# A change to a kernel

A Trainium2 kernel in raw Bass. Each change is traced through the code before it is run; then its result is given, and at the end why.

## The inputs

From the reference program:

~~~python
kernel_name = 'mk_prb_d1_jaxref_r4_b26716'
_drawn_inputs = setup_inputs
def setup_inputs(seed: int=0):
    np.random.seed(seed)
    _w = jnp.asarray
    def _L0_attn_setup():
        import jax, jax.numpy as jnp
        import numpy as np
        import math
        D_MODEL = 512
        NUM_HEADS = 16
        HEAD_DIM = D_MODEL // NUM_HEADS
        key = jax.random.key(seed)
        k_x, k_wqkv, k_bqkv, k_wo, k_bo = jax.random.split(key, 5)
        B, S = (2, 512)
        scale = 1.0 / math.sqrt(D_MODEL)
        return {'x': jax.random.normal(k_x, (B, S, D_MODEL), dtype=jnp.float32), 'w_qkv': jax.random.normal(k_wqkv, (3 * D_MODEL, D_MODEL), dtype=jnp.float32) * scale, 'b_qkv': jax.random.normal(k_bqkv, (3 * D_MODEL,), dtype=jnp.float32) * 0.01, 'w_out': jax.random.normal(k_wo, (D_MODEL, D_MODEL), dtype=jnp.float32) * scale, 'b_out': jax.random.normal(k_bo, (D_MODEL,), dtype=jnp.float32) * 0.01}
    _L0_attn_in = _L0_attn_setup()
    def _L0_ffn_setup():
        import jax, jax.numpy as jnp
        import numpy as np
        HIDDEN = 512
        INTER = 1408
        B, S = (2, 512)
        def _ternary(key, shape):
            return jax.random.randint(key, shape, -1, 2).astype(jnp.float32)
        key = jax.random.key(seed)
        ks = jax.random.split(key, 7)
        x = jax.random.normal(ks[0], (B, S, HIDDEN), dtype=jnp.float32)
        gate_w = _ternary(ks[1], (INTER, HIDDEN))
        up_w = _ternary(ks[2], (INTER, HIDDEN))
        down_w = _ternary(ks[3], (HIDDEN, INTER))
        gate_s = jax.random.uniform(ks[4], (INTER,), minval=0.01, maxval=0.1, dtype=jnp.float32)
        up_s = jax.random.uniform(ks[5], (INTER,), minval=0.01, maxval=0.1, dtype=jnp.float32)
        down_s = jax.random.uniform(ks[6], (HIDDEN,), minval=0.01, maxval=0.1, dtype=jnp.float32)
        return {'x': x, 'gate_w': gate_w, 'up_w': up_w, 'down_w': down_w, 'gate_s': gate_s, 'up_s': up_s, 'down_s': down_s}
    _L0_ffn_in = _L0_ffn_setup()
    _d = {'L0_attn_x': _L0_attn_in['x'], 'L0_attn_w_qkv': _L0_attn_in['w_qkv'], 'L0_attn_b_qkv': _L0_attn_in['b_qkv'], 'L0_attn_w_out': _L0_attn_in['w_out'], 'L0_attn_b_out': _L0_attn_in['b_out'], 'L0_ffn_gate_w': _L0_ffn_in['gate_w'], 'L0_ffn_up_w': _L0_ffn_in['up_w'], 'L0_ffn_down_w': _L0_ffn_in['down_w'], 'L0_ffn_gate_s': _L0_ffn_in['gate_s'], 'L0_ffn_up_s': _L0_ffn_in['up_s'], 'L0_ffn_down_s': _L0_ffn_in['down_s']}
    _x0 = _d['L0_attn_x']
    _d['L0_attn_x'] = jax.random.normal(jax.random.fold_in(jax.random.key(seed), 1), (16, 512, 512), dtype=_x0.dtype)
    del _x0
    return _d
def setup_inputs(seed=0):
    import zlib
    import numpy as np
    out = dict(_drawn_inputs(seed))
    spreads = {}
    factors = {'L0_attn_b_qkv': 8.0, 'L0_attn_b_out': 8.0}
    for name, (base, spread) in spreads.items():
        noise = np.random.default_rng([zlib.crc32(name.encode()), seed]).standard_normal(out[name].shape)
        drawn = base * np.exp(spread * noise) if base else spread * noise
        out[name] = jnp.asarray(drawn.astype(out[name].dtype))
    for name, factor in factors.items():
        out[name] = (out[name] * factor).astype(out[name].dtype)
    return out
~~~

## The kernel

This version passes the check below. Parts that the changes do not touch are left out, as marked.

~~~python
from contextlib import ExitStack
import concourse.bass as bass
from concourse import mybir
ACT = mybir.ActivationFunctionType
ALU = mybir.AluOpType
AX = mybir.AxisListType
F32 = mybir.dt.float32
F16 = mybir.dt.float16
I32 = mybir.dt.int32
D = 512
S = 512
NG = 4
HPG = 4
INTER = 1408
NI = INTER // 128
EPS = 1e-5
XS = 2.0 ** 11
WS = 2.0 ** 13
QS = 2.0 ** 4
PS = 2.0 ** 15
HS = 2.0 ** 4
MASK = -1.0e30
U = 10
NSB = 4
NHT = 14
NSTAT = 8
class Waits:
    def __init__(self, eng):
        self.eng = eng
        self.seen = {}
    def wait_ge(self, sem, value):
        if value > self.seen.get(sem.name, 0):
            self.eng.wait_ge(sem, value)
            self.seen[sem.name] = value
def fused_block(nc, x, w_qkv, b_qkv, w_out, b_out, gate, up, down, gate_s, up_s, down_s, out):
    B = x.shape[0]
    args = (B, x, w_qkv, b_qkv, w_out, b_out, gate, up, down, gate_s, up_s, down_s, out)
    with ExitStack() as ctx:
        flag = fast_path(nc, ctx, *args)
        general = nc.values_load(flag[0:1, 0:1], min_val=0, max_val=3)
    with nc.If(general > 0), ExitStack() as ctx:
        general_path(nc, ctx, *args)
    nc.end_ifs()
def segs(u):
    p, k = divmod(u, 5)
    if k < 2:
        return [(2 * p + k, 3, 0)]
    if k < 4:
        return [(2 * p + k - 2, 2, 0), (2 * p + k - 2, 0, 384)]
    return [(2 * p, 1, 0), (2 * p + 1, 1, 256)]
def fast_path(nc, ctx, B, x, w_qkv, b_qkv, w_out, b_out, gate, up, down, gate_s, up_s, down_s, out):
    sb = lambda name, shape, dt: ctx.enter_context(nc.sbuf_tensor(name, shape, dt))
    sem = lambda name: ctx.enter_context(nc.semaphore(name))
    NGRP = 4 * B
    NU = U * NGRP
    NF = 2 * NI * B
# ... lines 57 to 66 left out
    def carve(n):
        parts[0] += n
        return small[:, parts[0] - n:parts[0]]
# ... lines 70 to 74 left out
    flag, flag_i = fl[0:1, 0:4], fl[0:1, 4:5].bitcast(I32)
# ... lines 76 to 79 left out
    qkp = [sb(f"qkp{i}", [128, 4, 512], F16) for i in range(2)]
# ... lines 81 to 86 left out
    x0 = [ht[:, NHT - 8 + 2 * t:NHT - 6 + 2 * t].rearrange("p a b c -> p (a b c)").bitcast(F32) for t in range(4)]
    att = sb("att", [128, 2, 4, 512], F16)
    res = [sb(f"res{i}", [128, 512], F32) for i in range(4)]
    dtmp = sb("dtmp", [128, 512], F32)
    xin = [sb(f"xin{i}", [128, 512], F32) for i in range(2)]
    xs32 = sb("xs32", [128, 512], F32)
    xhl = [sb(f"xhl{i}", [128, 2, 512], F16) for i in range(2)]
    bank = [ctx.enter_context(nc.psum_tensor(f"bank{i}", [128, 512], F32)) for i in range(8)]
    s_s, s_qk, s_v, s_av, s_o, s_gu, s_dn, s_oe, s_flag = (sem("s_" + n) for n in ("s", "qk", "v", "av", "o", "gu", "dn", "oe", "flag"))
    a_exp, a_hi, a_q32, a_vh, a_a32, a_ft, a_xh, a_w, a_wo, a_ms = (sem("a_" + n) for n in ("exp", "hi", "q32", "vh", "a32", "ft", "xh", "w", "wo", "ms"))
    v_max, v_rc, v_rec, v_lo, v_fa, v_fh, v_vl, v_oy, v_dd = (sem("v_" + n) for n in ("max", "rc", "rec", "lo", "fa", "fh", "vl", "oy", "dd"))
    v_bn, v_bna, v_var, v_xs, v_xl, v_w, v_wo, v_peak, v_most, v_chk, v_end = (
        sem("v_" + n) for n in ("bn", "bna", "var", "xs", "xl", "w", "wo", "peak", "most", "chk", "end"))
    p_qh, p_ql, p_ah, p_al, p_hh, p_fl, p_res, p_dy = (sem("p_" + n) for n in ("qh", "ql", "ah", "al", "hh", "fl", "res", "dy"))
    p_rs, p_xh, p_w, p_ne, p_set = (sem("p_" + n) for n in ("rs", "xh", "w", "ne", "set"))
    d_small = [sem(f"d_small{i}") for i in range(5)]
    d_w = [sem(f"d_w{i}") for i in range(15)]
    d_x0 = [sem(f"d_x0{i}") for i in range(4)]
    d_xin = [sem(f"d_xin{i}") for i in range(2)]
    d_xT = [sem(f"d_xT{i}") for i in range(4)]
    d_stk = [sem(f"d_stk{i}") for i in range(4)]
    d_pt = [sem(f"d_pt{i}") for i in range(4)]
    d_res = [sem(f"d_res{i}") for i in range(4)]
    d_last = sem("d_last")
    d_y = [sem(f"d_y{i}") for i in range(4)]
    F_WIN = ((2, 2, 4, 5), (0, 2, 4, 5, 8), (0, 2, 4, 5, 7, 8), (0, 0, 2, 3, 4, 5, 8))
    F_FIRST = 1
    f_at = {}
    f = F_FIRST
    for n in range(NU):
        G, k = divmod(n, U)
        for where in (2, 4, 5, 7, 8, 9) if G == 0 else F_WIN[G % 4]:
            if k == where and f < NF:
                f_at[n] = f_at.get(n, ()) + (f,)
                f += 1
    assert f == NF
    AV_K, QK_K = 4, (3, 6)
    v_at, o_at, d_at = {}, {}, {}
    for b in range(B):
        if b == 0:
            v_at[0] = (0, 1, 0)
            v_at[1] = (0, 1, 1)
        else:
            v_at[40 * b] = (b, 0, 0)
            v_at[40 * b + 1] = (b, 0, 1)
            v_at[40 * b + 17] = (b, 1, 0)
            v_at[40 * b + 29] = (b, 1, 1)
        for t, k in enumerate((19, 21, 37, 39)):
            d_at[40 * b + k] = (b, t)
        if b < B - 1:
            for t, k in enumerate((47, 48, 49, 51)):
                o_at[40 * b + k] = (b, t)
    av_at = {U * (G + 1) + AV_K: G for G in range(NGRP)}
    qk_at = {U * G + (1 if G % 4 == 3 and c == 0 else QK_K[c]): (G + 2, c) for G in range(NGRP - 2) for c in range(2)}
    norm_at = {}
    for b in range(1, B):
        for t in range(4):
            norm_at[40 * b - 40 + 4 * t + (3 if b == 1 else 0)] = (b, t)
    ffn_names = [(name, k) for k in range(NI) for name in ("wg", "wu", "wd")]
    check_at = {40 * (1 + c // 4) + (18, 22, 26, 30)[c % 4]: c for c in range(3 * NI)}
# ... lines 147 to 160 left out
    LAST = NU + 6
    early_bank = [bank[i] for i in (4, 5, 0, 1)]
    job_bank, job_free, drained = {}, {}, []
    def job(name, drain, value):
        j = len(drained)
        job_bank[name] = bank[6 + j % 2]
        job_free[name] = drained[j - 2] if j > 1 else None
        drained.append((drain, value))
    job(("v", 0, 0, 0), v_vl, 1)
    job(("qk", 0, 0), a_q32, 1)
    job(("qk", 0, 1), a_q32, 2)
    job(("v", 0, 0, 1), v_vl, 2)
    job(("qk", 1, 0), a_q32, 3)
    job(("qk", 1, 1), a_q32, 4)
    for n in range(NU + U):
        if n in d_at:
            job(("d", *d_at[n]), v_dd, 4 * d_at[n][0] + d_at[n][1] + 1)
        if n in av_at:
            job(("av", av_at[n]), a_a32, av_at[n] + 1)
        if n in qk_at:
# ... lines 181 to 184 left out
        if n in o_at:
            job(("o", *o_at[n]), v_oy, 4 * o_at[n][0] + o_at[n][1] + 1)
    pair = lambda t, i: t[:, 2 * i:2 * i + 2, :].rearrange("p a b -> p (a b)").bitcast(F32)
    stage = [(res[i][:, :], 16 + i) for i in range(4)]
    stage += [(pair(att[:, i // 2], i % 2), 15) for i in range(4)]
    stage += [(pair(xnT[1], i), 8) for i in range(4)]
    stage += [(x0[2], 15), (x0[3], 20), (dtmp[:, :], 20)]
    flat = lambda w: w.rearrange("p a b -> p (a b)")
    chunks, w_slot = [], []
    def qkv_chunk(n, m):
        chunks.append(("split", ("wqkv", m), w_qkv[m], flat(wqkv[:, 0, m]), flat(wqkv[:, 1, m])))
        w_slot.append(n)
    def gate_up_chunks(n, i):
        chunks.append(("act", ("wg", i), gate[i], flat(wg[:, i]), None))
        chunks.append(("pool", ("wu", i), up[i], flat(wu[:, i]), None))
        w_slot.extend((n, n))
    def down_chunk(n, i):
        chunks.append(("pool" if i % 2 else "act", ("wd", i), down[i], wd[:, i], None))
        w_slot.append(n)
    for m in (8, 9, 0, 4, 1, 5, 10, 11):
        qkv_chunk(-1, m)
    gate_up_chunks(-1, 0)
    qkv_chunk(-1, 2)
    qkv_chunk(-1, 6)
    for n, i in ((-1, 1), (1, 2), (2, 3), (4, 4), (5, 5), (6, 6), (8, 7)):
        gate_up_chunks(n, i)
    qkv_chunk(9, 3)
    gate_up_chunks(10, 8)
    down_chunk(10, 0)
    qkv_chunk(11, 7)
    gate_up_chunks(12, 9)
    down_chunk(12, 1)
    gate_up_chunks(13, 10)
    for n, i in ((13, 2), (13, 3), (14, 4), (14, 5), (15, 6), (15, 7), (16, 8), (16, 9), (18, 10)):
        down_chunk(n, i)
    W_FIRST, W_EARLY = w_slot.index(1), 18
    NCH = len(chunks)
    slot_of, before = [], []
    for n in range(NCH):
        last = lambda i: max([m for m in range(n) if slot_of[m] == i], default=-1)
        free = [i for i in range(len(stage)) if stage[i][1] > w_slot[n] and (n >= 12 or i < 12)]
        slot_of.append(min(free, key=lambda i: (last(i), i)))
        before.append(last(slot_of[n]))
    turn_of = [slot_of[:n].count(slot_of[n]) for n in range(NCH)]
    slot_last = [max(n for n in range(NCH) if slot_of[n] == i) for i in range(len(stage))]
    stage = [buf for buf, n in stage]
    w_load = [max([w_slot[n] - 4, 0] + [w_slot[before[n]] + 1] * (before[n] >= 0)) for n in range(NCH)]
    on_act = [sum(c[0] != "pool" for c in chunks[:n + 1]) for n in range(NCH)]
    on_pool = [sum(c[0] == "pool" for c in chunks[:n + 1]) for n in range(NCH)]
    lows = [sum(c[0] == "split" for c in chunks[:n + 1]) for n in range(NCH)]
    finished = [{"split": (v_w, lows[n]), "act": (a_w, on_act[n]), "pool": (p_w, on_pool[n])}[c[0]] for n, c in enumerate(chunks)]
    ready = {c[1]: finished[n] for n, c in enumerate(chunks)}
    for k in range(4):
        ready["wout", k] = (v_wo, k + 1)
    def xn_waits(w, b, tiles=(0, 1, 2, 3)):
        for t in tiles:
            w.wait_ge(d_xT[t], 16 * (b + 1))
    def tensor_program(eng):
        w = Waits(eng)
        mm = lambda o, lhs, rhs, start, stop, **k: eng.matmul(o, lhs, rhs, start=start, stop=stop, skip_group_check=True, **k)
        def scores(n):
            G, u = divmod(n, U)
            st, bk = stk[G % 2], bank[n % NSB]
            w.wait_ge(d_stk[2 * (G % 2) + u // 5], 96 * (G // 2 + 1))
            w.wait_ge(v_lo, n - NSB + 1)
            for j, qt, off in segs(u):
                W = 128 * (qt + 1)
                i = mm(bk[:, off:off + W], st[:, j, 0, 128 * qt:128 * qt + 128], st[:, j, 1, 0:W], True, True)
            i.then_inc(s_s, 1)
        def job_bank_free(name):
            if job_free[name]:
                w.wait_ge(*job_free[name])
            return job_bank[name]
        def qk(G, c):
            b, g = divmod(G, 4)
            m, xt = g + 4 * c, xnT[b % 2]
            w.wait_ge(*ready["wqkv", m])
            xn_waits(w, b)
            bk = job_bank_free(("qk", G, c))
            for kt in range(4):
                for wp, xp in ((0, 0), (0, 1), (1, 0)):
                    i = mm(bk[:, :], wqkv[:, wp, m, kt], xt[:, 4 * xp + kt], kt == 0 and not wp and not xp, kt == 3 and wp == 1)
            i.then_inc(s_qk, 1)
        def v(b, hf, tp):
            xt = xnT[b % 2]
            w.wait_ge(*ready["wqkv", 8 + 2 * hf])
            w.wait_ge(*ready["wqkv", 9 + 2 * hf])
            xn_waits(w, b, (2 * tp, 2 * tp + 1))
            bk = job_bank_free(("v", b, hf, tp))
            for tl in range(2):
                for kt in range(4):
                    for wp, xp in ((0, 0), (1, 0), (0, 1)):
                        i = mm(bk[:, 256 * tl:256 * tl + 256], xt[:, 4 * xp + kt, 128 * (2 * tp + tl):128 * (2 * tp + tl) + 128],
                               wqkv[:, wp, 8 + 2 * hf:10 + 2 * hf, kt], kt == 0 and not wp and not xp, kt == 3 and xp == 1)
            i.then_inc(s_v, 1)
        def av(G):
            b, g = divmod(G, 4)
            for qt in range(4):
                w.wait_ge(d_pt[qt], 16 * (2 * G + 2))
            w.wait_ge(v_vl, 4 * b + 2 * (g // 2) + 2)
            bk = job_bank_free(("av", G))
# ... lines 286 to 294 left out
        def out_products(bk, t, lo, hi):
            prods = [(kt, ap, wp) for kt in range(4) for ap, wp in ((0, 0), (0, 1), (1, 0))]
            for kt, ap, wp in prods[lo:hi]:
                i = mm(bk[:, :], att[:, ap, kt, 128 * t:128 * t + 128], wout[:, wp, kt], kt == 0 and not ap and not wp, kt == 3 and ap == 1)
            return i
        def o(b, t):
            for k in range(4):
                w.wait_ge(*ready["wout", k])
            w.wait_ge(p_al, 4 * b + 4)
            bk = job_bank_free(("o", b, t))
            out_products(bk, t, 0, 12).then_inc(s_o, 1)
        def gate_up(f):
            b, c = divmod(f, 2 * NI)
            hf, k = divmod(c, NI)
            xt, bk = xnT[b % 2], bank[4 + f % 2]
            w.wait_ge(*ready["wg", k])
            w.wait_ge(*ready["wu", k])
            xn_waits(w, b)
            w.wait_ge(v_fh, f - 1)
            for z, wt in enumerate((wg, wu)):
                for kt in range(4):
                    for xp in range(2):
                        i = mm(bk[:, 256 * z:256 * z + 256], wt[:, k, kt], xt[:, 4 * xp + kt, 256 * hf:256 * hf + 256],
                               kt == 0 and xp == 0, kt == 3 and xp == 1)
            i.then_inc(s_gu, 1)
        def down_product(b, t):
            f0 = 22 * b + 11 * (t // 2)
            for k in range(NI):
                w.wait_ge(*ready["wd", k])
            w.wait_ge(p_fl, f0 + NI)
            bk = job_bank_free(("d", b, t))
            for k in range(NI):
                for pp in range(2):
                    i = mm(bk[:, :], ht[:, (f0 + k) % NHT, pp, 128 * (t % 2):128 * (t % 2) + 128], wd[:, k],
                           k == 0 and pp == 0, k == NI - 1 and pp == 1)
            i.then_inc(s_dn, 1)
        v(0, 0, 0)
        qk(0, 0)
        qk(0, 1)
        v(0, 0, 1)
        qk(1, 0)
        qk(1, 1)
        for f in range(F_FIRST):
            gate_up(f)
        for n in range(LAST):
            if n < NU:
                scores(n)
            if NU <= n < NU + 4:
                t = n - NU
                w.wait_ge(p_al, 4 * B - 1)
                w.wait_ge(v_fh, NF)
                if t >= 2:
                    w.wait_ge(v_lo, NU - 5 + t)
                out_products(early_bank[t], t, 0, 9).then_inc(s_oe, 1)
            if n in d_at:
                down_product(*d_at[n])
# ... lines 351 to 354 left out
            if n in v_at:
                v(*v_at[n])
            if n in o_at:
                o(*o_at[n])
            for f in f_at.get(n, ()):
                gate_up(f)
        w.wait_ge(s_oe, 4)
        w.wait_ge(p_al, 4 * B)
        for t in range(4):
            out_products(early_bank[t], t, 9, 12).then_inc(s_o, 1)
        w.wait_ge(v_chk, 1)
        w.wait_ge(v_lo, NU)
        eng.matmul(bank[3][0:1, 0:3], ones[:, :], flag_p[:, 0:3], start=True, stop=True).then_inc(s_flag, 1)
    def scalar_program(eng):
        w = Waits(eng)
        def weight(n):
            kind, key, src, hi, lo = chunks[n]
            if kind != "pool":
                w.wait_ge(d_w[slot_of[n]], 16 * (turn_of[n] + 1))
                eng.activation(hi, stage[slot_of[n]], ACT.Copy, scale=WS if kind == "split" else 1.0).then_inc(a_w, 1)
        def wout_high(k):
            w.wait_ge(d_xin[k % 2], 16 * xin_turn["wout", k])
            eng.activation(wout[:, 0, k], xin[k % 2][:, :], ACT.Copy, scale=WS).then_inc(a_wo, 1)
        def count_misses(c):
            w.wait_ge(p_ne, c + 1)
            eng.activation(xin[c % 2][:, :], xin[c % 2][:, :], ACT.Abs, accum_out=miss[:, c:c + 1]).then_inc(a_ms, 1)
        def tanh(f):
            k = f % NI
            w.wait_ge(p_set, 7)
            w.wait_ge(v_fh, f - 2)
            w.wait_ge(s_gu, f + 1)
            eng.activation(ft[f % 3][:, :], bank[4 + f % 2][:, 0:256], ACT.Tanh, scale=gsh[:, k:k + 1]).then_inc(a_ft, 1)
        def drain_qk(G, c):
            m = G % 4 + 4 * c
            w.wait_ge(p_set, 7)
            w.wait_ge(p_ql, 2 * G + c)
            w.wait_ge(s_qk, 2 * G + c + 1)
            eng.activation(q32[1][:, :], job_bank["qk", G, c][:, :], ACT.Identity, bias=bq[:, m:m + 1],
                           scale=QS / (XS * WS)).then_inc(a_q32, 1)
        def drain_av(G):
            g = G % 4
            w.wait_ge(p_al, G)
            w.wait_ge(s_av, G + 1)
            eng.activation(q32[0][:, :], job_bank["av", G][:, :], ACT.Identity, bias=bq[:, 8 + g:9 + g], scale=1.0 / PS).then_inc(a_a32, 1)
        def v_high(b, hf, tp):
            psum = job_bank["v", b, hf, tp][:, :].rearrange("p (a f) -> p a f", a=2)
            if b:
                w.wait_ge(s_av, 4 * (b - 1) + 2 * hf + 2)
            w.wait_ge(s_v, 4 * b + 2 * hf + tp + 1)
            eng.activation(vv[:, 0, 2 * tp:2 * tp + 2, 256 * hf:256 * hf + 256], psum, ACT.Copy, scale=QS / (XS * WS)).then_inc(a_vh, 1)
        def high(n):
# ... lines 406 to 410 left out
            for j, qt, off in segs(u):
                w.wait_ge(d_pt[qt], 16 * (2 * G + j // 2))
            w.wait_ge(v_rec, n // 2 + 1)
            for k, (j, qt, off) in enumerate(segs(u)):
# ... lines 415 to 417 left out
        def exponent(n):
            pb = bank[n % NSB]
            w.wait_ge(v_max, n + 1)
            for k, (j, qt, off) in enumerate(segs(n % U)):
                c, W = 2 * (n % NSTAT) + k, 128 * (qt + 1)
                i = eng.activation(pb[:, off:off + W], pb[:, off:off + W], ACT.Exp, bias=st_m[:, c:c + 1], scale=-1.0,
                                   accum_out=st_s[:, c:c + 1])
            i.then_inc(a_exp, 1)
        for t in range(4):
            hl = xhl[t][:, 0] if t < 2 else phl[3][:, t - 2, 0]
            w.wait_ge(v_xs, t + 1)
            eng.activation(hl, x0[t], ACT.Copy).then_inc(a_xh, 1)
            weight(t)
        for n in range(4, 7):
            weight(n)
        v_high(0, 0, 0)
        weight(7)
        drain_qk(0, 0)
        for n in range(8, 11):
            weight(n)
        drain_qk(0, 1)
        weight(11)
        v_high(0, 0, 1)
        for n in range(12, W_FIRST):
            weight(n)
        drain_qk(1, 0)
        drain_qk(1, 1)
        for f in range(F_FIRST):
            tanh(f)
        for n in range(LAST):
            for f in f_at.get(n - 1, ()):
                tanh(f)
            if n - 1 in qk_at:
                drain_qk(*qk_at[n - 1])
            if n - 1 in v_at:
# ... lines 453 to 466 left out
    def vector_program(eng):
        w = Waits(eng)
        def weight_low(n):
            kind, key, src, hi, lo = chunks[n]
            if kind == "split":
                w.wait_ge(a_w, on_act[n])
                eng.scalar_tensor_tensor(lo, stage[slot_of[n]], WS, hi, ALU.mult, ALU.subtract).then_inc(v_w, 1)
        def wout_low(k):
            w.wait_ge(a_wo, k + 1)
            eng.scalar_tensor_tensor(wout[:, 1, k], xin[k % 2][:, :], WS, wout[:, 0, k], ALU.mult, ALU.subtract).then_inc(v_wo, 1)
        def statistics(i, t, xi):
            st = lst[t]
            eng.bn_stats(st[:, 0:6], xi).then_inc(v_bn, 1)
            w.wait_ge(v_bn, i + 1)
            eng.bn_aggr(st[:, 6:8], st[:, 0:6]).then_inc(v_bna, 1)
            w.wait_ge(v_bna, i + 1)
            eng.tensor_scalar(st[:, 5:6], st[:, 7:8], EPS, 1.0 / (XS * XS), op0=ALU.add, op1=ALU.mult).then_inc(v_var, 1)
        def scaled(i, t, xs, xi):
            st = lst[t]
            w.wait_ge(v_xl, i if i > 4 else 0)
            w.wait_ge(p_rs, i + 1)
            eng.tensor_scalar(xs, xi, st[:, 6:7], st[:, 8:9], op0=ALU.subtract, op1=ALU.mult).then_inc(v_xs, 1)
        def reciprocals(n):
            c0 = 2 * (n % NSTAT)
            if n == 0:
                w.wait_ge(p_set, 3)
            w.wait_ge(a_exp, n + 2)
            eng.reciprocal(st_r[:, c0:c0 + 4], st_s[:, c0:c0 + 4]).then_inc(v_rc, 1)
            w.wait_ge(v_rc, n // 2 + 1)
            eng.tensor_scalar(st_r[:, c0:c0 + 4], st_r[:, c0:c0 + 4], PS, None, op0=ALU.mult).then_inc(v_rec, 1)
        def maximum(n):
            bk = bank[n % NSB]
            if n == 0:
                w.wait_ge(p_set, 2)
            w.wait_ge(s_s, n + 1)
            for k, (j, qt, off) in enumerate(segs(n % U)):
                c, W = 2 * (n % NSTAT) + k, 128 * (qt + 1)
                i = eng.tensor_tensor_reduce(
                    out=bk[:, off:off + W], in0=bk[:, off:off + W], in1=mask[:, 512 - W:512],
                    scale=-(32.0 ** -0.5) / (QS * QS), scalar=3.0e38, op0=ALU.add, op1=ALU.min, accum_out=st_m[:, c:c + 1])
            i.then_inc(v_max, 1)
        def low(n):
            pb = bank[n % NSB]
            w.wait_ge(a_hi, n + 1)
            for k, (j, qt, off) in enumerate(segs(n % U)):
                c, W = 2 * (n % NSTAT) + k, 128 * (qt + 1)
                i = eng.scalar_tensor_tensor(phl[qt][:, j % 2, 1], pb[:, off:off + W], st_r[:, c:c + 1], phl[qt][:, j % 2, 0],
                                             ALU.mult, ALU.subtract)
            i.then_inc(v_lo, 1)
        def hidden(f):
            k = f % NI
            tt, hh, bk = ft[f % 3], fh[f % 3], bank[4 + f % 2]
            w.wait_ge(a_ft, f + 1)
            eng.scalar_tensor_tensor(tt[:, :], tt[:, :], 1.0, bk[:, 0:256], ALU.add, ALU.mult).then_inc(v_fa, 1)
            w.wait_ge(p_set, 8)
            w.wait_ge(p_fl, f - 2)
            w.wait_ge(v_fa, f + 1)
            eng.scalar_tensor_tensor(hh[:, :], bk[:, 256:512], cis[:, k:k + 1], tt[:, :], ALU.mult, ALU.mult).then_inc(v_fh, 1)
        def v_low(b, hf, tp):
            psum = job_bank["v", b, hf, tp][:, :].rearrange("p (a f) -> p a f", a=2)
            part = lambda p: vv[:, p, 2 * tp:2 * tp + 2, 256 * hf:256 * hf + 256]
            w.wait_ge(a_vh, 4 * b + 2 * hf + tp + 1)
            eng.scalar_tensor_tensor(part(1), psum, QS / (XS * WS), part(0), ALU.mult, ALU.subtract).then_inc(v_vl, 1)
        def out_add(b, t):
            bk = job_bank["o", b, t] if b < B - 1 else early_bank[t]
            w.wait_ge(p_dy, 4 * b + t + 1)
            w.wait_ge(s_o, 4 * b + t + 1)
            eng.scalar_tensor_tensor(res[t][:, :], bk[:, :], 1.0 / (QS * WS), res[t][:, :], ALU.mult, ALU.add).then_inc(v_oy, 1)
        def down_scale(b, t):
            w.wait_ge(p_set, 9)
            w.wait_ge(*finished[slot_last[14]])
            w.wait_ge(p_dy, 4 * b + t)
            w.wait_ge(s_dn, 4 * b + t + 1)
            eng.tensor_tensor(dtmp[:, :], job_bank["d", b, t][:, :], dsc[:, :], ALU.mult).then_inc(v_dd, 1)
        def check_most(i):
            if i < 16:
                src = flat(wqkv[:, 0, i]) if i < 12 else wout[:, 0, i - 12]
                w.wait_ge(*ready[("wqkv", i) if i < 12 else ("wout", i - 12)])
            else:
                src = (bq[:, :], cis[:, :], dsc[:, :])[i - 16]
            eng.tensor_reduce(most[:, i:i + 1], src, AX.X, ALU.max, apply_absolute_value=True).then_inc(v_most, 1)
        def check_peak(c):
            name, k = ffn_names[c]
            w.wait_ge(*ready[name, k])
            src = {"wg": flat(wg[:, k]), "wu": flat(wu[:, k]), "wd": wd[:, k]}[name]
            eng.tensor_reduce(peak[:, c:c + 1], src, AX.X, ALU.max, apply_absolute_value=True).then_inc(v_peak, 1)
        def check_end():
            col = lambda a, b=None: most[:, a:(b or a + 1)]
            w.wait_ge(v_xs, 4 * B)
            w.wait_ge(v_most, 19)
            w.wait_ge(v_peak, 3 * NI)
            eng.tensor_reduce(flag_p[:, 1:2], col(8, 12), AX.X, ALU.max)
            eng.tensor_reduce(flag_p[:, 2:3], col(12, 16), AX.X, ALU.max).then_inc(v_end, 1)
            w.wait_ge(v_end, 1)
            eng.tensor_scalar(flag_p[:, 1:3], flag_p[:, 1:3], WS / 1024, None, op0=ALU.is_ge)
            w.wait_ge(a_ms, 3 * NI)
            eng.tensor_scalar(miss[:, :], miss[:, :], 0.0, None, op0=ALU.not_equal)
            eng.tensor_scalar(peak[:, :], peak[:, :], 1.0, None, op0=ALU.is_gt)
# ... lines 565 to 573 left out
        def check_flag():
            w.wait_ge(s_flag, 1)
            eng.tensor_scalar(flag[:, 0:1], bank[3][0:1, 0:1], 0.5, None, op0=ALU.is_gt)
            eng.tensor_scalar(flag[:, 1:3], bank[3][0:1, 1:3], 0.5, None, op0=ALU.is_lt).then_inc(v_end, 1)
            w.wait_ge(v_end, 4)
            eng.tensor_reduce(flag[:, 3:4], flag[:, 0:3], AX.X, ALU.add).then_inc(v_end, 1)
            w.wait_ge(v_end, 5)
            eng.tensor_copy(flag_i[:, :], flag[:, 3:4]).then_inc(v_end, 1)
        def first_statistics(t):
            w.wait_ge(d_x0[t], 16)
            statistics(t, t, x0[t])
        def first_scaled(t):
            w.wait_ge(p_rs, t + 1)
            eng.tensor_scalar(x0[t], x0[t], lst[t][:, 6:7], lst[t][:, 8:9], op0=ALU.subtract, op1=ALU.mult).then_inc(v_xs, 1)
        def first_low(t):
            hl = xhl[t][:, :, :] if t < 2 else phl[3][:, t - 2]
            w.wait_ge(a_xh, t + 1)
            eng.tensor_tensor(hl[:, 1], x0[t], hl[:, 0], ALU.subtract).then_inc(v_xl, 1)
        first_statistics(0)
        first_statistics(1)
# ... lines 594 to 605 left out
        for n in range(2, 7):
            weight_low(n)
        v_low(0, 0, 0)
        for n in range(7, W_FIRST):
            weight_low(n)
        v_low(0, 0, 1)
        for f in range(F_FIRST):
            hidden(f)
        for n in range(LAST):
            if n % 2 == 0 and 2 <= n <= NU:
                reciprocals(n - 2)
            if n < NU:
                maximum(n)
            if n - 1 in d_at:
# ... lines 620 to 632 left out
            if n - 4 in norm_at:
                b, t = norm_at[n - 4]
                hl = xhl[t % 2]
                w.wait_ge(p_xh, 4 * b + t - 3)
                eng.tensor_tensor(hl[:, 1], xs32[:, :], hl[:, 0], ALU.subtract).then_inc(v_xl, 1)
            if n - 2 in norm_at:
                b, t = norm_at[n - 2]
# ... lines 640 to 654 left out
    def gpsimd_program(eng):
        w = Waits(eng)
        def weight(n):
            kind, key, src, hi, lo = chunks[n]
            if kind == "pool":
                w.wait_ge(d_w[slot_of[n]], 16 * (turn_of[n] + 1))
                eng.tensor_scalar(hi, stage[slot_of[n]], 1.0, 1.0, op0=ALU.mult, op1=ALU.mult).then_inc(p_w, 1)
        def compare(c):
            name, k = ffn_names[c]
            w16 = {"wg": flat(wg[:, k]), "wu": flat(wu[:, k]), "wd": wd[:, k]}[name]
            w.wait_ge(*ready[name, k])
            w.wait_ge(d_xin[c % 2], 16 * xin_turn["check", c])
            eng.tensor_tensor(xin[c % 2][:, :], xin[c % 2][:, :], w16, ALU.subtract).then_inc(p_ne, 1)
        def split_qk(G, c):
            kp, s = qkp[G % 2], q32[1]
            hi, lo = ((1, 0), (2, 3))[c]
            i = 2 * G + c + 1
            for p in range(2):
                w.wait_ge(d_stk[2 * (G % 2) + p], 96 * (G // 2))
            w.wait_ge(a_q32, i)
            eng.tensor_scalar(kp[:, hi], s[:, :], 1.0, 1.0, op0=ALU.mult, op1=ALU.mult).then_inc(p_qh, 1)
            w.wait_ge(p_qh, i)
            eng.tensor_tensor(kp[:, lo], s[:, :], kp[:, hi], ALU.subtract).then_inc(p_ql, 1)
        def split_av(G):
            b, g = divmod(G, 4)
            w.wait_ge(s_o, 4 * b)
            if G == 0:
                for i in (4, 5, 6, 7):
                    w.wait_ge(*finished[slot_last[i]])
            w.wait_ge(a_a32, G + 1)
            eng.tensor_scalar(att[:, 0, g], q32[0][:, :], 1.0, 1.0, op0=ALU.mult, op1=ALU.mult).then_inc(p_ah, 1)
            w.wait_ge(p_ah, G + 1)
            eng.tensor_tensor(att[:, 1, g], q32[0][:, :], att[:, 0, g], ALU.subtract).then_inc(p_al, 1)
        def split_hidden(f):
            hs, hh = ht[:, f % NHT], fh[f % 3]
            if f >= NHT:
                w.wait_ge(s_dn, 2 * ((f - NHT) // NI) + 2)
            elif f >= NHT - 4:
                w.wait_ge(*finished[slot_last[12 + (f - NHT + 4) // 2]])
            w.wait_ge(v_fh, f + 1)
            eng.tensor_scalar(hs[:, 0], hh[:, :], 1.0, 1.0, op0=ALU.mult, op1=ALU.mult).then_inc(p_hh, 1)
            w.wait_ge(p_hh, f + 1)
            eng.tensor_tensor(hs[:, 1], hh[:, :], hs[:, 0], ALU.subtract).then_inc(p_fl, 1)
        def residual(b, t):
            w.wait_ge(d_small[4], 16)
            w.wait_ge(d_res[t], 16 * (b + 1))
            eng.tensor_tensor(res[t][:, :], res[t][:, :], bout[:, :], ALU.add).then_inc(p_res, 1)
        def down_add(b, t):
            w.wait_ge(p_res, 4 * b + t + 1)
            w.wait_ge(v_dd, 4 * b + t + 1)
            eng.tensor_tensor(res[t][:, :], res[t][:, :], dtmp[:, :], ALU.add).then_inc(p_dy, 1)
        def root(i, t):
            st = lst[t]
            w.wait_ge(v_var, i + 1)
            eng.tensor_tensor(st[:, 8:9], st[:, 5:6], half[:, :], ALU.pow).then_inc(p_rs, 1)
        def load_xin(what):
            i = what[-1] % 2
            if xin_free[what]:
                w.wait_ge(*xin_free[what])
            if what[0] == "norm":
                src = x[what[1], 128 * what[2]:128 * what[2] + 128, :]
            elif what[0] == "wout":
                src = w_out[what[1]]
            else:
                name, k = ffn_names[what[1]]
                src = {"wg": gate, "wu": up, "wd": down}[name][k]
            eng.dma_start(xin[i][:, :], src).then_inc(d_xin[i], 16)
        def store_y(b, t):
            w.wait_ge(v_oy, 4 * b + t + 1)
            eng.dma_start(out[b, 128 * t:128 * t + 128, :], res[t][:, :]).then_inc(d_y[t], 16)
        def load_res(b, t):
            if b:
                w.wait_ge(d_y[t], 16 * b)
            else:
                w.wait_ge(*finished[slot_last[t]])
            eng.dma_start(res[t][:, :], x[b, 128 * t:128 * t + 128, :]).then_inc(d_res[t], 16)
        eng.memset(mask[:, :], 0.0).then_inc(p_set, 1)
# ... lines 732 to 742 left out
        w.wait_ge(d_small[1], 16)
        w.wait_ge(d_small[2], 16)
        eng.tensor_tensor(cis[:, :], gsh[:, :], cis[:, :], ALU.mult).then_inc(p_set, 1)
        w.wait_ge(p_set, 5)
        eng.tensor_scalar(gsh[:, :], gsh[:, :], 0.5 / XS, 1.0, op0=ALU.mult, op1=ALU.mult).then_inc(p_set, 2)
        eng.tensor_scalar(cis[:, :], cis[:, :], 0.5 * HS / (XS * XS), 1.0, op0=ALU.mult, op1=ALU.mult).then_inc(p_set, 1)
        for n in range(10):
            weight(n)
        split_qk(0, 0)
        split_qk(0, 1)
        for n in range(10, W_FIRST):
            weight(n)
        split_qk(1, 0)
        split_qk(1, 1)
        w.wait_ge(d_small[3], 16)
        eng.tensor_scalar(dsc[:, :], dsc[:, :], 1.0 / HS, 1.0, op0=ALU.mult, op1=ALU.mult).then_inc(p_set, 1)
        load_xin(xin_load_at[-1])
        for f in range(F_FIRST):
            split_hidden(f)
        for n in range(LAST):
            if n - 1 in norm_at:
                b, t = norm_at[n - 1]
                root(4 * b + t, t)
            if n - 1 in qk_at:
                split_qk(*qk_at[n - 1])
# ... lines 768 to 796 left out
                load_res(*res_at[n])
    def sync_program(eng):
        w = Waits(eng)
        def load_weight(n):
            if before[n] >= 0:
                w.wait_ge(*finished[before[n]])
            if slot_of[n] in (12, 13):
                w.wait_ge(v_xl, slot_of[n] - 9)
            eng.dma_start(stage[slot_of[n]], chunks[n][2]).then_inc(d_w[slot_of[n]], 16)
        def turn_x(b, t, hl):
            w.wait_ge(v_xl, 4 * b + t + 1)
            if b == 1:
                for i in (8, 9, 10, 11):
                    w.wait_ge(*finished[slot_last[i]])
            if b >= 2:
                w.wait_ge(s_gu, 22 * (b - 1))
                w.wait_ge(s_v, 4 * (b - 1))
                w.wait_ge(s_qk, 8 * (b - 1))
            eng.dma_start_transpose(xnT[b % 2][:, :, 128 * t:128 * t + 128], flat(hl)).then_inc(d_xT[t], 16)
        def stack(G, p, blks):
            w.wait_ge(s_s, U * (G - 2) + 5 * p + 5)
            w.wait_ge(p_ql, 2 * G + 2)
            for blk in blks:
                a, step = ((1, 1), (1, 2), (0, 2))[blk]
                for j in (2 * p, 2 * p + 1):
                    eng.dma_start(stk[G % 2][32 * blk:32 * blk + 32, j],
                                  qkp[G % 2][32 * j:32 * j + 32, a:a + step + 1:step, :]).then_inc(d_stk[2 * (G % 2) + p], 16)
        def turn_p(G, p, qt, n):
            nb = 4 * (qt + 1)
            w.wait_ge(s_av, G)
            w.wait_ge(v_lo, n + 1)
            eng.dma_start_transpose(pt[p][:, 12 * qt:12 * qt + nb, :],
                                    phl[qt][:, :, :, :].rearrange("p a b c -> p (a b c)")).then_inc(d_pt[qt], 16)
        for t in range(4):
            eng.dma_start(x0[t], x[0, 128 * t:128 * t + 128, :]).then_inc(d_x0[t], 16)
        for n in range(3):
            load_weight(n)
# ... lines 834 to 837 left out
            turn_x(0, t, xhl[t] if t < 2 else phl[3][:, t - 2])
            load_weight(4 + t)
        for i, (dst, src) in enumerate(((dsc, down_s), (bout, b_out))):
            eng.dma_start(dst[:, :], src.to_broadcast([128, 512])).then_inc(d_small[i + 3], 16)
        for n in range(8, W_EARLY):
            load_weight(n)
        stack(0, 0, (0, 1, 2))
        stack(0, 1, (0, 1, 2))
        for n in range(LAST):
            G, k = divmod(n, U)
            if k == 1 and G:
                turn_p(G - 1, 1, 2, n - 3)
                turn_p(G - 1, 1, 0, n - 3)
            if k == 2 and G:
                turn_p(G - 1, 1, 1, n - 3)
            if n < NU:
                if k in (2, 4) and G + 1 < NGRP:
                    stack(G + 1, k // 4, (0, 1))
                if k in (3, 5) and G + 1 < NGRP:
                    stack(G + 1, k // 5, (2,))
                if k == 5:
                    turn_p(G, 0, 3, n - 4)
                if k == 6:
                    turn_p(G, 0, 2, n - 3)
                    turn_p(G, 0, 0, n - 3)
                if k == 7:
# ... lines 864 to 885 left out
def general_path(nc, ctx, B, x, w_qkv, b_qkv, w_out, b_out, gate, up, down, gate_s, up_s, down_s, out):
    sb = lambda name, shape, dt=F32: ctx.enter_context(nc.sbuf_tensor("g_" + name, shape, dt))
    pe, dve, act, pool, sp = nc.tensor, nc.vector, nc.scalar, nc.gpsimd, nc.sync
    loads = ctx.enter_context(nc.semaphore("g_loads"))
# ... lines 890 to 894 left out
    at = sb("at", [128, 4, 512])
# ... lines 896 to 914 left out
    ps = [ctx.enter_context(nc.psum_tensor(f"g_ps{i}", [128, 512], F32)) for i in range(8)]
    loaded = [0]
    def load(dst, src):
        sp.dma_start(dst, src).then_inc(loads, 16)
        loaded[0] += 16
    def step():
        if loaded[0]:
            sp.wait_ge(loads, loaded[0])
            loaded[0] = 0
            nc.all_engine_barrier()
            sp.sem_clear(loads)
        nc.all_engine_barrier()
    def product(o, pairs):
        for n, (w, m) in enumerate(pairs):
            pe.matmul(o, w, m, start=n == 0, stop=n == len(pairs) - 1)
# ... lines 930 to 1058 left out
_INS = ["L0_attn_x", "L0_attn_w_qkv", "L0_attn_b_qkv", "L0_attn_w_out", "L0_attn_b_out", "L0_ffn_gate_w",
        "L0_ffn_up_w", "L0_ffn_down_w", "L0_ffn_gate_s", "L0_ffn_up_s", "L0_ffn_down_s"]
def kernel(**inputs):
# ... lines 1062 to 1066 left out
    tiles = lambda w: w.reshape(w.shape[0] // 128, 128, 4, 128).transpose(0, 3, 2, 1).reshape(-1, 128, 512)
# ... lines 1068 to 1083 left out
    for name, v in laid.items():
        v = _np.ascontiguousarray(v)
        arrays[f"in_{name}_dram"] = v
        args.append(nc.dram_tensor(f"in_{name}_dram", v.shape, _mybir.dt.from_np(v.dtype), kind="ExternalInput").ap())
    args.append(nc.dram_tensor("out_0_dram", a["L0_attn_x"].shape, _mybir.dt.from_np(_np.dtype("float32")), kind="ExternalOutput").ap())
# ... lines 1089 to 1092 left out
~~~

## The check

Each version is built for the chip and then run in the instruction-level simulator with its race detector on. The run must end, and the outputs must be finite and agree with the reference within bounds. A version can fail by a data race, a semaphore race, a deadlock, NaN or inf, wrong values, a read of memory that it has not written, or a refusal by the build. The simulator fills memory that was never written with NaN and refuses most reads of bytes that still belong to an earlier tile. The race detector takes semaphore waits and drains, with what follows from them, as order. Queue order serves between TensorE's matmuls and transposes, except in the row-tile case below; on another engine it does not order a compute instruction's write after an earlier compute instruction's read, whatever the distance. It also counts as data races, when nothing orders them, two engines on one PSUM bank and 32-partition quadrant, reads included; two matmuls from different row tiles of one tiling mode into one bank and quadrant; and two Pool instructions in which different Q7 cores both read or both write the same 16 partitions, the cores being counted from each operand's start partition. A wait on an engine's compute instruction covers its earlier compute instructions. Most reads of SBUF or PSUM bytes last written under another tensor's name are refused, padding included.

## Change 1, to the kernel above

~~~diff
--- before.py
+++ after.py
@@ -100,7 +100,7 @@
     p_qh, p_ql, p_ah, p_al, p_hh, p_fl, p_res, p_dy = (sem("p_" + n) for n in ("qh", "ql", "ah", "al", "hh", "fl", "res", "dy"))
     p_rs, p_xh, p_w, p_ne, p_set = (sem("p_" + n) for n in ("rs", "xh", "w", "ne", "set"))
     d_small = [sem(f"d_small{i}") for i in range(5)]
-    d_w = [sem(f"d_w{i}") for i in range(15)]
+    d_w = [sem(f"d_w{i}") for i in range(17)]
     d_x0 = [sem(f"d_x0{i}") for i in range(4)]
     d_xin = [sem(f"d_xin{i}") for i in range(2)]
     d_xT = [sem(f"d_xT{i}") for i in range(4)]
@@ -110,12 +110,12 @@
     d_last = sem("d_last")
     d_y = [sem(f"d_y{i}") for i in range(4)]
     F_WIN = ((2, 2, 4, 5), (0, 2, 4, 5, 8), (0, 2, 4, 5, 7, 8), (0, 0, 2, 3, 4, 5, 8))
-    F_FIRST = 1
+    F_FIRST = 0
     f_at = {}
     f = F_FIRST
     for n in range(NU):
         G, k = divmod(n, U)
-        for where in (2, 4, 5, 7, 8, 9) if G == 0 else F_WIN[G % 4]:
+        for where in (4, 4, 5, 7, 8, 8, 9) if G == 0 else F_WIN[G % 4]:
             if k == where and f < NF:
                 f_at[n] = f_at.get(n, ()) + (f,)
                 f += 1
@@ -124,8 +124,8 @@
     v_at, o_at, d_at = {}, {}, {}
     for b in range(B):
         if b == 0:
-            v_at[0] = (0, 1, 0)
-            v_at[1] = (0, 1, 1)
+            v_at[2] = (0, 1, 0)
+            v_at[5] = (0, 1, 1)
         else:
             v_at[40 * b] = (b, 0, 0)
             v_at[40 * b + 1] = (b, 0, 1)
@@ -137,7 +137,8 @@
             for t, k in enumerate((47, 48, 49, 51)):
                 o_at[40 * b + k] = (b, t)
     av_at = {U * (G + 1) + AV_K: G for G in range(NGRP)}
-    qk_at = {U * G + (1 if G % 4 == 3 and c == 0 else QK_K[c]): (G + 2, c) for G in range(NGRP - 2) for c in range(2)}
+    qk_at = {0: (1, 0), 1: (1, 1)}
+    qk_at |= {U * G + (1 if G % 4 == 3 and c == 0 else QK_K[c]): (G + 2, c) for G in range(NGRP - 2) for c in range(2)}
     norm_at = {}
     for b in range(1, B):
         for t in range(4):
@@ -170,8 +171,6 @@
     job(("qk", 0, 0), a_q32, 1)
     job(("qk", 0, 1), a_q32, 2)
     job(("v", 0, 0, 1), v_vl, 2)
-    job(("qk", 1, 0), a_q32, 3)
-    job(("qk", 1, 1), a_q32, 4)
     for n in range(NU + U):
         if n in d_at:
             job(("d", *d_at[n]), v_dd, 4 * d_at[n][0] + d_at[n][1] + 1)
@@ -188,7 +187,7 @@
     stage = [(res[i][:, :], 16 + i) for i in range(4)]
     stage += [(pair(att[:, i // 2], i % 2), 15) for i in range(4)]
     stage += [(pair(xnT[1], i), 8) for i in range(4)]
-    stage += [(x0[2], 15), (x0[3], 20), (dtmp[:, :], 20)]
+    stage += [(x0[0], 10), (x0[1], 13), (x0[2], 15), (x0[3], 20), (dtmp[:, :], 20)]
     flat = lambda w: w.rearrange("p a b -> p (a b)")
     chunks, w_slot = [], []
     def qkv_chunk(n, m):
@@ -201,34 +200,30 @@
     def down_chunk(n, i):
         chunks.append(("pool" if i % 2 else "act", ("wd", i), down[i], wd[:, i], None))
         w_slot.append(n)
-    for m in (8, 9, 0, 4, 1, 5, 10, 11):
+    at = lambda: max(2 + (len(chunks) - 14) * 2 // 5, -1 if len(chunks) < 14 else 0)
+    for m in (8, 9, 0, 4, 1, 5, 10, 11, 2, 6):
         qkv_chunk(-1, m)
-    gate_up_chunks(-1, 0)
-    qkv_chunk(-1, 2)
-    qkv_chunk(-1, 6)
-    for n, i in ((-1, 1), (1, 2), (2, 3), (4, 4), (5, 5), (6, 6), (8, 7)):
-        gate_up_chunks(n, i)
-    qkv_chunk(9, 3)
-    gate_up_chunks(10, 8)
-    down_chunk(10, 0)
-    qkv_chunk(11, 7)
-    gate_up_chunks(12, 9)
-    down_chunk(12, 1)
-    gate_up_chunks(13, 10)
-    for n, i in ((13, 2), (13, 3), (14, 4), (14, 5), (15, 6), (15, 7), (16, 8), (16, 9), (18, 10)):
-        down_chunk(n, i)
-    W_FIRST, W_EARLY = w_slot.index(1), 18
+    for i in range(8):
+        gate_up_chunks(-1 if i < 2 else at(), i)
+    qkv_chunk(at(), 3)
+    qkv_chunk(at(), 7)
+    for i in range(8, NI):
+        gate_up_chunks(at(), i)
+    for i in range(NI):
+        down_chunk(at(), i)
+    W_FIRST, W_EARLY = 14, 20
     NCH = len(chunks)
     slot_of, before = [], []
     for n in range(NCH):
         last = lambda i: max([m for m in range(n) if slot_of[m] == i], default=-1)
-        free = [i for i in range(len(stage)) if stage[i][1] > w_slot[n] and (n >= 12 or i < 12)]
+        free = [i for i in range(len(stage)) if stage[i][1] > w_slot[n] + (chunks[n][0] == "split") and (n >= 12 or i < 12)]
         slot_of.append(min(free, key=lambda i: (last(i), i)))
         before.append(last(slot_of[n]))
     turn_of = [slot_of[:n].count(slot_of[n]) for n in range(NCH)]
     slot_last = [max(n for n in range(NCH) if slot_of[n] == i) for i in range(len(stage))]
     stage = [buf for buf, n in stage]
-    w_load = [max([w_slot[n] - 4, 0] + [w_slot[before[n]] + 1] * (before[n] >= 0)) for n in range(NCH)]
+    done = [w_slot[n] + (chunks[n][0] == "split") for n in range(NCH)]
+    w_load = [max([w_slot[n] - 4, 0] + [done[before[n]] + 1] * (before[n] >= 0)) for n in range(NCH)]
     on_act = [sum(c[0] != "pool" for c in chunks[:n + 1]) for n in range(NCH)]
     on_pool = [sum(c[0] == "pool" for c in chunks[:n + 1]) for n in range(NCH)]
     lows = [sum(c[0] == "split" for c in chunks[:n + 1]) for n in range(NCH)]
@@ -242,10 +237,20 @@
     def tensor_program(eng):
         w = Waits(eng)
         mm = lambda o, lhs, rhs, start, stop, **k: eng.matmul(o, lhs, rhs, start=start, stop=stop, skip_group_check=True, **k)
+        def first_scores(n, part):
+            kp, (j, qt, off) = qkp[0], segs(n)[part]
+            W = 128 * (qt + 1)
+            w.wait_ge(p_ql, 2)
+            w.wait_ge(v_lo, n - NSB + 1)
+            for k, (qp, kk) in enumerate(((1, 2), (1, 3), (0, 2))):
+                i = mm(bank[n % NSB][:, off:off + W], kp[32 * j:32 * j + 32, qp, 128 * qt:128 * qt + 128],
+                       kp[32 * j:32 * j + 32, kk, 0:W], k == 0, k == 2, tile_position=(32 * j, 0))
+            if part == len(segs(n)) - 1:
+                i.then_inc(s_s, 1)
         def scores(n):
             G, u = divmod(n, U)
             st, bk = stk[G % 2], bank[n % NSB]
-            w.wait_ge(d_stk[2 * (G % 2) + u // 5], 96 * (G // 2 + 1))
+            w.wait_ge(d_stk[2 * (G % 2) + u // 5], 96 * ((G - 1) // 2 + 1))
             w.wait_ge(v_lo, n - NSB + 1)
             for j, qt, off in segs(u):
                 W = 128 * (qt + 1)
@@ -332,12 +337,12 @@
         qk(0, 0)
         qk(0, 1)
         v(0, 0, 1)
-        qk(1, 0)
-        qk(1, 1)
-        for f in range(F_FIRST):
-            gate_up(f)
         for n in range(LAST):
-            if n < NU:
+            if n < U:
+                first_scores(n, 0)
+                if n % 5 in (2, 3):
+                    first_scores(n, 1)
+            elif n < NU:
                 scores(n)
             if NU <= n < NU + 4:
                 t = n - NU
@@ -358,6 +363,8 @@
                 o(*o_at[n])
             for f in f_at.get(n, ()):
                 gate_up(f)
+            if n in (4, 9):
+                first_scores(n, 1)
         w.wait_ge(s_oe, 4)
         w.wait_ge(p_al, 4 * B)
         for t in range(4):
@@ -433,17 +440,12 @@
         v_high(0, 0, 0)
         weight(7)
         drain_qk(0, 0)
-        for n in range(8, 11):
+        weight(8)
+        drain_qk(0, 1)
+        weight(9)
+        v_high(0, 0, 1)
+        for n in range(10, W_FIRST):
             weight(n)
-        drain_qk(0, 1)
-        weight(11)
-        v_high(0, 0, 1)
-        for n in range(12, W_FIRST):
-            weight(n)
-        drain_qk(1, 0)
-        drain_qk(1, 1)
-        for f in range(F_FIRST):
-            tanh(f)
         for n in range(LAST):
             for f in f_at.get(n - 1, ()):
                 tanh(f)
@@ -534,7 +536,7 @@
             eng.scalar_tensor_tensor(res[t][:, :], bk[:, :], 1.0 / (QS * WS), res[t][:, :], ALU.mult, ALU.add).then_inc(v_oy, 1)
         def down_scale(b, t):
             w.wait_ge(p_set, 9)
-            w.wait_ge(*finished[slot_last[14]])
+            w.wait_ge(*finished[slot_last[16]])
             w.wait_ge(p_dy, 4 * b + t)
             w.wait_ge(s_dn, 4 * b + t + 1)
             eng.tensor_tensor(dtmp[:, :], job_bank["d", b, t][:, :], dsc[:, :], ALU.mult).then_inc(v_dd, 1)
@@ -609,8 +611,6 @@
         for n in range(7, W_FIRST):
             weight_low(n)
         v_low(0, 0, 1)
-        for f in range(F_FIRST):
-            hidden(f)
         for n in range(LAST):
             if n % 2 == 0 and 2 <= n <= NU:
                 reciprocals(n - 2)
@@ -669,8 +669,10 @@
             kp, s = qkp[G % 2], q32[1]
             hi, lo = ((1, 0), (2, 3))[c]
             i = 2 * G + c + 1
+            if G == 2:
+                w.wait_ge(s_s, U)
             for p in range(2):
-                w.wait_ge(d_stk[2 * (G % 2) + p], 96 * (G // 2))
+                w.wait_ge(d_stk[2 * (G % 2) + p], 96 * ((G - 1) // 2))
             w.wait_ge(a_q32, i)
             eng.tensor_scalar(kp[:, hi], s[:, :], 1.0, 1.0, op0=ALU.mult, op1=ALU.mult).then_inc(p_qh, 1)
             w.wait_ge(p_qh, i)
@@ -689,8 +691,8 @@
             hs, hh = ht[:, f % NHT], fh[f % 3]
             if f >= NHT:
                 w.wait_ge(s_dn, 2 * ((f - NHT) // NI) + 2)
-            elif f >= NHT - 4:
-                w.wait_ge(*finished[slot_last[12 + (f - NHT + 4) // 2]])
+            elif f >= NHT - 8:
+                w.wait_ge(*finished[slot_last[12 + (f - NHT + 8) // 2]])
             w.wait_ge(v_fh, f + 1)
             eng.tensor_scalar(hs[:, 0], hh[:, :], 1.0, 1.0, op0=ALU.mult, op1=ALU.mult).then_inc(p_hh, 1)
             w.wait_ge(p_hh, f + 1)
@@ -746,19 +748,13 @@
         w.wait_ge(p_set, 5)
         eng.tensor_scalar(gsh[:, :], gsh[:, :], 0.5 / XS, 1.0, op0=ALU.mult, op1=ALU.mult).then_inc(p_set, 2)
         eng.tensor_scalar(cis[:, :], cis[:, :], 0.5 * HS / (XS * XS), 1.0, op0=ALU.mult, op1=ALU.mult).then_inc(p_set, 1)
-        for n in range(10):
-            weight(n)
         split_qk(0, 0)
         split_qk(0, 1)
         for n in range(10, W_FIRST):
             weight(n)
-        split_qk(1, 0)
-        split_qk(1, 1)
         w.wait_ge(d_small[3], 16)
         eng.tensor_scalar(dsc[:, :], dsc[:, :], 1.0 / HS, 1.0, op0=ALU.mult, op1=ALU.mult).then_inc(p_set, 1)
         load_xin(xin_load_at[-1])
-        for f in range(F_FIRST):
-            split_hidden(f)
         for n in range(LAST):
             if n - 1 in norm_at:
                 b, t = norm_at[n - 1]
@@ -800,8 +796,8 @@
         def load_weight(n):
             if before[n] >= 0:
                 w.wait_ge(*finished[before[n]])
-            if slot_of[n] in (12, 13):
-                w.wait_ge(v_xl, slot_of[n] - 9)
+            if 12 <= slot_of[n] < 16:
+                w.wait_ge(v_xl, slot_of[n] - 11)
             eng.dma_start(stage[slot_of[n]], chunks[n][2]).then_inc(d_w[slot_of[n]], 16)
         def turn_x(b, t, hl):
             w.wait_ge(v_xl, 4 * b + t + 1)
@@ -841,8 +837,6 @@
             eng.dma_start(dst[:, :], src.to_broadcast([128, 512])).then_inc(d_small[i + 3], 16)
         for n in range(8, W_EARLY):
             load_weight(n)
-        stack(0, 0, (0, 1, 2))
-        stack(0, 1, (0, 1, 2))
         for n in range(LAST):
             G, k = divmod(n, U)
             if k == 1 and G:
@@ -851,10 +845,10 @@
             if k == 2 and G:
                 turn_p(G - 1, 1, 1, n - 3)
             if n < NU:
-                if k in (2, 4) and G + 1 < NGRP:
-                    stack(G + 1, k // 4, (0, 1))
-                if k in (3, 5) and G + 1 < NGRP:
-                    stack(G + 1, k // 5, (2,))
+                if k in (2 + 2 * (G == 0), 4 + 2 * (G == 0)) and G + 1 < NGRP:
+                    stack(G + 1, k // (4 + 2 * (G == 0)), (0, 1))
+                if k in (3 + 2 * (G == 0), 5 + 2 * (G == 0)) and G + 1 < NGRP:
+                    stack(G + 1, k // (5 + 2 * (G == 0)), (2,))
                 if k == 5:
                     turn_p(G, 0, 3, n - 4)
                 if k == 6:
~~~

### Trace

1. Hunks in order.
- `d_w` grows from 15 to 17 semaphores.
- `F_FIRST` becomes 0; group 0's gate/up windows become (4,4,5,7,8,8,9).
- `v_at` for batch 0 moves to n = 2 and 5.
- `qk_at` gains 0:(1,0) and 1:(1,1); the two prologue jobs for G = 1 go.
- `stage` gains `x0[0]`, `x0[1]` (slots 12, 13); `x0[2]`, `x0[3]`, `dtmp` become 14 to 16.
- The slots of the chunks from 14 on come from `at()`, with `W_FIRST` 14 and `W_EARLY` 20; split chunks count one slot longer.
- `first_scores` reads `qkp[0]` in 32-row tiles into banks 0 to 3, replacing `scores` for n < 10.
- `scores` and `split_qk` shift their `d_stk` counts; `split_qk(2, c)` gains `w.wait_ge(s_s, U)`.
- Prologue calls leave the TensorE, ScalarE, VectorE and Pool programs.
- `down_scale`, `split_hidden` and `load_weight` follow the new slot numbers.
- `stack(0, ..)` is removed; `stack(1, ..)` moves to k = 4 to 7.

2. Staging slots. Chunks 0 to 9 are splits, 10 to 13 are gate/up 0 and 1. The first 12 use slots 0 to 11; chunks 12 to 16 use slots 12 to 16; chunk 17 returns to slot 0 and waits on `finished[0]`. Is `x0[0]` overwritten while still read? `load_weight` waits `v_xl` ≥ slot − 11, so slot 12 waits for 1. `first_low(0)` gives that after reading `x0[0]`, and itself waits `a_xh` 1, which covers ScalarE's read. `split_hidden(6)` waits `slot_last[12]`, and ht slots 6 and 7 are `x0[0]`. Those waits close the reuse. With 45 chunks, `at()` ends at 2 + 30·2//5 = 14, below the expiry 20 of `dtmp`, so `free` is never empty there.

3. Pool's removed `range(10)` loop. All ten chunks are "split", and Pool's `weight` acts only on "pool", so nothing is lost.

4. Job banks. Jobs 0 to 3 are v000, qk00, qk01, v001. The loop then gives qk10, qk11 (n = 0, 1), v010 (n = 2), qk20 (n = 3), v011 (n = 5), qk21 (n = 6), assuming the partly unprinted v branch follows `v_at`. `qk_at` keys 0 and 1 collide with none of 3, 6, 13, 16, .., 31, 36 and so on.

5. Arithmetic of `first_scores`. `split_qk` puts q low, q high, k high, k low into `qkp` slots 0, 1, 2, 3. The products (1,2), (1,3), (0,2) are high-high, high-low, low-high, as the removed stacking gave. Operands start at partition 32j, matching `tile_position=(32 * j, 0)`, which the Trainium skill's TensorE page allows at 0/32/64/96.

6. Row tiles meeting in one bank. For u = 4 and 9, `segs` gives j = 2p and 2p + 1 in one bank. The PSUM page warns that different row tiles must not write one bank and quadrant at once. Part 1 is issued only after `gate_up`: at n = 4 after f = 0 and 1, at n = 9 after f = 6, both full-array work. Does any other pair meet? At k = 2 and 3 both parts have the same j; reuse of a bank four slots later waits `v_lo`. Full-height matmuls occupy every row group between the two parts, so no concurrent row tiles follow from the printed order, though the detector's treatment of it is not stated.

7. Stack counts. `d_stk` for G = 1 reaches 96, and `scores` asks 96·((1−1)//2+1) = 96. For G = 2 it asks 96·(1//2+1) = 96, the first fill now that `stack(0)` is gone. For G = 3 it asks 192. `split_qk(3)` asks 96·(2//2) = 96, the fill from G = 1. These agree.

8. Pool's new wait. `split_qk(2, 0)` overwrites `qkp[0]`, so it waits `s_s` ≥ 10. `qk_at[3]` = (2,0), and Pool runs `if n - 1 in qk_at`, so it stands there in its iteration 4 until the tenth score increment. That increment belongs to n = 9: `segs(9)` has two parts, and `i.then_inc(s_s, 1)` comes with part 1, issued after the gate/up work of n = 9. Can everything before that point run while Pool is held?

9. The gate/up work up to there: `f_at[4]` = (0,1), `f_at[5]` = (2), `f_at[7]` = (3), `f_at[8]` = (4,5), `f_at[9]` = (6). On TensorE `gate_up(5)` at n = 8 waits `v_fh` ≥ 4, so `hidden(3)` must have finished. `hidden(3)` waits `a_ft` ≥ 4, which is `tanh(3)`.

10. ScalarE runs `tanh(3)` in iteration 8, because `for f in f_at.get(n - 1, ())` with `f_at[7]` = (3). Iteration 7 comes first on its queue, and there `n - 1` = 6 is in `qk_at` as (2,1), so `drain_qk(2, 1)` waits `p_ql` ≥ 2·2 + 1 = 5. `split_qk(0,0)` to `(1,1)` bring `p_ql` to 4; the fifth increment is from `split_qk(2, 0)`, the very call that Pool holds at `s_s` ≥ 10.

11. Is there an escape through the `Waits` cache? Pool's `seen` for `s_s` is at most what it has waited for, and no earlier printed Pool call waits on `s_s`; even a cached value would mean that the semaphore had reached it. The only increments of `s_s` are one per n. Before n = 9's, the count is at most 9. So the circle is: Pool waits for score 9; TensorE's score 9 part 1 is behind `gate_up(5)`; that needs VectorE's `hidden(3)`; that needs ScalarE's `tanh(3)`; that stands behind `drain_qk(2, 1)`; that needs Pool.

12. A second strand leads to the same place: `hidden(3)` also waits `p_fl` ≥ 1, and Pool's `split_hidden(0)` sits in its unprinted lines, presumably after the blocked call. The circle of step 11 does not need that.

13. Does the sequence reach this point? `qk(2, 0)` at n = 3 needs only free banks and weights; `drain_qk(2, 0)` needs `p_ql` 4, which exists. Nothing printed fails earlier for certain. The row-tile order of step 6 is a possible earlier complaint, not a certain one. The circle holds on every schedule, since each engine keeps its program order and each wait names a single missing increment. The forecast is a hang in the first group of scores.

Verdict before the run: it deadlocks (chance of passing: 4 in 100).

### Result

The version failed with a data race.

~~~text
PsumBankConflict: PSUM bank conflict (core 0): PE WRITE(bank0) and the earlier PE WRITE(bank0) both use PSUM bank 0, partitions 0-31, and nothing orders them: the earlier instruction is PE instruction #153 and engine PE is only synchronized with PE instructions through #108. PSUM collision: two Tensor Engine matmuls from different row tiles (stationary operands at SBUF partitions 0 and 32, tiling mode 32x128) write the same PSUM bank quadrant (partitions 0-127 and 0-127) without ordering. The PE array runs different row tiles of one tiling mode concurrently; on trn2 this is NRT error 1004 (PSUM_COLLISION) at 4 or more fp32 columns per matmul and silently wrong sums at 1-2 columns.
Prior Instruction I-225 :  PE Matmult out=[dt.float32@bank0_set:[[512, 128], [1, 256]]] in=[dt.float16@qkp0_set+1024:[[2048, 32], [1, 256]], dt.float16@qkp0_set+128:[[2048, 32], [1, 128]]] start_tensor_calc=False stop_tensor_calc=True tile_size=(32, 128) tile_position=(0, 0) 
Current Instruction I-262 :  PE Matmult out=[dt.float32@bank0_set+256:[[512, 128], [1, 256]]] in=[dt.float16@qkp0_set+66560:[[2048, 32], [1, 256]], dt.float16@qkp0_set+66176:[[2048, 32], [1, 128]]] start_tensor_calc=True stop_tensor_calc=False tile_size=(32, 128) tile_position=(32, 0) 
~~~

## Trying a fix

The message pairs two writes to bank 0: I-225 (PE #153), `tile_position=(0, 0)`, columns 0 to 255, and I-262, `(32, 0)`, from column 256. They are the two parts of `first_scores(4, ...)`: `segs(4)` is `[(0, 1, 0), (1, 1, 256)]`. Queue order does not serve across row tiles of one tiling mode in one bank and quadrant, and the gate/up work between them supplies no wait. `segs(9)` repeats this with tiles 64 and 96 in bank 1. The delayed `first_scores(n, 1)` sets it off. One repair is to have TensorE wait for part 0's completion; part 1 can then follow at once. Steps 8 to 11's circle lies behind it, so `qk(2, c)` must move past score 9. The new windows also make `gate_up(2)` need `hidden(0)` one slot after its product; that is likely another circle if `hidden` runs two slots late.

~~~diff
--- before.py
+++ after.py
@@ -110,4 +110,5 @@
     d_last = sem("d_last")
     d_y = [sem(f"d_y{i}") for i in range(4)]
+    s_part = sem("s_part")
     F_WIN = ((2, 2, 4, 5), (0, 2, 4, 5, 8), (0, 2, 4, 5, 7, 8), (0, 0, 2, 3, 4, 5, 8))
     F_FIRST = 0
@@ -116,5 +117,5 @@
     for n in range(NU):
         G, k = divmod(n, U)
-        for where in (4, 4, 5, 7, 8, 8, 9) if G == 0 else F_WIN[G % 4]:
+        for where in (2, 2, 4, 5, 7, 8, 9) if G == 0 else F_WIN[G % 4]:
             if k == where and f < NF:
                 f_at[n] = f_at.get(n, ()) + (f,)
@@ -139,5 +140,5 @@
     av_at = {U * (G + 1) + AV_K: G for G in range(NGRP)}
     qk_at = {0: (1, 0), 1: (1, 1)}
-    qk_at |= {U * G + (1 if G % 4 == 3 and c == 0 else QK_K[c]): (G + 2, c) for G in range(NGRP - 2) for c in range(2)}
+    qk_at |= {U * G + (9 + c if G == 0 else 1 if G % 4 == 3 and c == 0 else QK_K[c]): (G + 2, c) for G in range(NGRP - 2) for c in range(2)}
     norm_at = {}
     for b in range(1, B):
@@ -243,4 +244,6 @@
             w.wait_ge(p_ql, 2)
             w.wait_ge(v_lo, n - NSB + 1)
+            if part and n % 5 == 4:
+                w.wait_ge(s_part, n // 5 + 1)
             for k, (qp, kk) in enumerate(((1, 2), (1, 3), (0, 2))):
                 i = mm(bank[n % NSB][:, off:off + W], kp[32 * j:32 * j + 32, qp, 128 * qt:128 * qt + 128],
@@ -248,4 +251,6 @@
             if part == len(segs(n)) - 1:
                 i.then_inc(s_s, 1)
+            elif n % 5 == 4:
+                i.then_inc(s_part, 1)
         def scores(n):
             G, u = divmod(n, U)
@@ -341,5 +346,5 @@
             if n < U:
                 first_scores(n, 0)
-                if n % 5 in (2, 3):
+                if n % 5 > 1:
                     first_scores(n, 1)
             elif n < NU:
@@ -364,6 +369,4 @@
             for f in f_at.get(n, ()):
                 gate_up(f)
-            if n in (4, 9):
-                first_scores(n, 1)
         w.wait_ge(s_oe, 4)
         w.wait_ge(p_al, 4 * B)
~~~

`s_part` reaches 1 and 2 on the last matmuls of part 0 at n = 4 and 9, and TensorE waits for each before part 1. With `qk(2, 0)` and `qk(2, 1)` at n = 9 and 10, score 9 no longer stands behind Pool's wait for `s_s` 10; `stack(2, ..)` at n = 12 still finds `p_ql` 6 coming. The windows keep the passing version's spacing of two slots. The left-out loop bodies and the new staging order remain the risk. Chance of passing: 62 in 100.

The patched version passed the check.

The run confirms that the reported race is gone; the patched version was not run on a chip. `s_part` cures it at both scores, 4 and 9. "supplies no wait" is false: `gate_up` has waits, but none that covers part 0. The patch gives up the gate/up work between the parts and the later windows of group 0. The window hunk rests on a guess at where `hidden` runs; neither it nor the `qk_at` hunk was tested alone.

## Why change 1 failed

The rule comes from the check: queue order serves between TensorE's matmuls and transposes, "except in the row-tile case below". A semaphore wait or a drain has to order two matmuls from different row tiles of one tiling mode in one bank and quadrant. Before the change `scores` read both heads from `st[:, j, ...]`, whose operands start at the same partition, so both matmuls were on one row tile and queue order was enough.

For a chip, the PSUM page makes concurrent row tiles in one bank a real collision. The TensorE page says matmuls start and end in program order, and 32 full-height matmuls separate the pair, so overlap looks unlikely by inference. The message instead treats the pair as unordered. Not run on a chip.

The trace in hindsight. Step 6 found the exact pair and let it go: "Full-height matmuls occupy every row group between the two parts", adding that "the detector's treatment of it is not stated". It is stated: the check names two such matmuls in one bank and quadrant as a race. The walk needed there was to look for a semaphore between `first_scores(4, 0)` and `first_scores(4, 1)`. `s_s` is incremented only by the last part. Both `gate_up` calls increment `s_gu` in between, but TensorE waits for nothing that follows those increments before part 1, so no such order existed. Step 13 repeated the error by calling this "a possible earlier complaint".

The circle of steps 8 to 11 recounts correctly from the printed lines. It closes after score 4, so the race is met first, and no run reached it. The patched version does not have it, since its `qk_at` puts `qk(2, 0)` and `qk(2, 1)` at n = 9 and 10, and ScalarE reaches `drain_qk(2, 1)` in iteration 11, after `tanh(3)`.

To carry over. When a change lets matmuls from different row tiles of one tiling mode write one PSUM bank and quadrant, look for a semaphore increment on the first tile's last matmul, or on a later TensorE compute instruction, and a wait that follows from it before the second, or for a drain between them; under this check, full-array matmuls queued between them are no substitute.
